# A change to a kernel

A Trainium2 kernel in raw Bass for eight cores. Each change is traced through the code before it is run; then its result is given, and at the end why.

## The inputs

The reference program's inputs, by name, type and shape, before any split over the cores:

~~~text
x: float32 [8, 64, 256]
ctx_768: float32 [8, 1601, 192]
L0_xattn_Wq: float32 [256, 1024]
L0_xattn_Wk: float32 [192, 1024]
L0_xattn_Wv: float32 [192, 1024]
L0_xattn_Wo: float32 [1024, 256]
L0_xattn_bo: float32 [256]
L0_attn_norm_w: float32 [256]
L0_attn_x_proj_w: float32 [144, 256]
L0_attn_dt_proj_w: float32 [256, 16]
L0_attn_dt_proj_b: float32 [256]
L0_attn_A_log: float32 [256, 64]
L0_attn_D: float32 [256]
L0_attn_out_proj_w: float32 [256, 256]
L0_ffn_weight: float32 [256, 256]
L0_ffn_bias: float32 [256]
~~~

## The kernel

This version passes the check below. Parts that the changes do not touch are left out, as marked.

~~~python
from contextlib import ExitStack
import numpy as np
import concourse.bass as bass
import concourse.mybir as mybir
F32 = mybir.dt.float32
F32R = mybir.dt.float32r
I32 = mybir.dt.int32
ALU = mybir.AluOpType
ACT = mybir.ActivationFunctionType
AX = mybir.AxisListType
P = 128
NCORES = 8
NQ, DM = 64, 256
NK, DC = 1601, 192
HEADS, DH = 16, 64
INNER = HEADS * DH
PAIRS = INNER // P
DT = DC - P
STATE, RANK = 64, 16
LN_EPS, RMS_EPS = 1e-5, 1e-6
FP6_MAX, FP6_BLOCK, SCALE_FLOOR = 7.5, 32, 1e-30
ROUND = 1.5 * 2.0 ** 23
KT = -(-NK // P)
KLAST = NK - (KT - 1) * P
NKP = NK + NK % 2
NG = 4
GROUPS = [(-(-KT * g // NG), -(-KT * (g + 1) // NG) - -(-KT * g // NG)) for g in range(NG)]
CHUNKS = [(k * P, min(n * P, NK - k * P)) for k, n in GROUPS]
RH, RW = DC + 2, 2 * DC + 2
PARTS = [(0, 32), (32, 32)]
NP = len(PARTS)
LAST = NP - 1
TILES = HEADS * NQ // P
TILE_PART = [p for p, (_, n) in enumerate(PARTS) for _ in range(HEADS * n // P)]
FIRST_TILE = [HEADS * q0 // P for q0, _ in PARTS]
LAST_TILE = [HEADS * (q0 + n) // P - 1 for q0, n in PARTS]
HEADS_IN = [P // n for _, n in PARTS]
RUNS = []
# ... lines 39 to 43 left out
NS = [512 // n for _, n in PARTS]
SG = [STATE // s for s in NS]
NCH = [2 * s for s in SG]
CH0 = [sum(NCH[:p]) for p in range(NP)]
BC_LOADS = 2
NLAST = PARTS[LAST][1]
K3 = 3 * NLAST
QGROUPS = HEADS // 4
EARLY_Q = -(-HEADS_IN[0] // 4)
Q_BATCHES = [(0, EARLY_Q), (EARLY_Q, EARLY_Q + 1), (EARLY_Q + 1, QGROUPS)]
WARM_UP = 11
PT_BUFS = 4
def tile_groups_needed(t):
    p = TILE_PART[t]
    return -(-HEADS_IN[p] * (t - FIRST_TILE[p] + 1) // 4)
STAGES = {"project": [24], "rc_rep": [24], "b_low": [24], "rs": [25], "dt_bias": [26],
          "dt": [27], "dtx": [27], "dta": [28, 28, 28, 28, 29, 30, 30, 31], "b_diag": [28, 28, 28, 28],
          "dtx_cols": [28], "dtx_low": [28], "decay": [29, 29, 30, 30, 31], "u": [29], "scan": [30]}
POOL_BY_TURNS = [f"{name} {i}" for i in range(4) for name in ("dta", "b_diag")]
TIMETABLE = [(step, k, i, name) for k, (name, at) in enumerate(STAGES.items()) for i, step in enumerate(at)]
TIMETABLE = sorted((step, POOL_BY_TURNS.index(f"{name} {i}") if f"{name} {i}" in POOL_BY_TURNS else -1 if k < 7 else 99, k, i, name)
                   for step, k, i, name in TIMETABLE)
WDT_STEP, XB_STEP = 13, 9
LATE_QK = {4 + k: EARLY_Q + 1 + k for k in range(QGROUPS - EARLY_Q - 1)}
WO_STEPS, OP_STEP = (6, 9), 14
FWQ_STEPS = [step for step in range(7, 4 * TILES) if step % 4 != 2]
def at_step(step):
    return [(0, name, i) for when, _, _, i, name in TIMETABLE if when == step]
def misc_turns():
    turns = []
    for step in range(4 * TILES):
        t, c = step // 4, step % 4
        if t >= 2 and c == 2:
            turns.append(("o", t - 2))
        if t >= 2 and c == 3:
            turns += [("ao", t - 2), ("out", t - 2)]
        for name, when in (("wdt", WDT_STEP), ("xb", XB_STEP), ("project", STAGES["project"][0])):
            if step == when:
                turns.append((name, 0))
    return turns + [("o", TILES - 2), ("ao", TILES - 2), ("out", TILES - 2), ("out", TILES - 1)]
MISC_TURNS = misc_turns()
def dta_on_act(p, i):
    return p == LAST and i in (6, 7)
def dta_on_pool(p, i):
    return not dta_on_act(p, i)
def gate_on_dve(p, i):
    return p == LAST and i >= 4
def chunks_done(where, p, i, yes):
    n = sum(where(pp, ii) == yes for pp in range(p) for ii in range(NCH[pp]))
    return n + sum(where(p, ii) == yes for ii in range(i + 1))
def key_rows(kt):
    return P if kt < KT - 1 else KLAST
def build_program():
    nc = bass.Bass("TRN2", target_bir_lowering=False)
    def din(name, shape):
        return nc.dram_tensor(name, shape, F32, kind="ExternalInput").ap()
# ... lines 100 to 107 left out
    out_d = nc.dram_tensor("out", [NQ, DM], F32, kind="ExternalOutput").ap()
    bc_scratch = nc.dram_tensor("bc_scratch", [P * NQ], F32, kind="Internal").ap()
    es = ExitStack()
    def sb(name, shape, dt=F32):
        return es.enter_context(nc.sbuf_tensor(name, shape, dt))
    def sem(name):
        return es.enter_context(nc.semaphore(name))
# ... lines 115 to 123 left out
    norm_c, dtb_c, D_c = cols[:, 0:2], cols[:, 2:4], cols[:, 4:6]
# ... lines 125 to 142 left out
    NMAX = max(n for _, n in PARTS)
# ... lines 144 to 148 left out
    bc = [sb("bc" + i, [P, n]) for i, n in per_part]
    zdt0 = sb("zdt_part0", [P, 2, PARTS[0][1]])
    sp = [sb("sp" + i, [P, 2, n]) for i, n in per_part]
    dt_ = [sb("dt" + i, [P, 2, n]) for i, n in per_part]
# ... lines 153 to 157 left out
    decay_buf = [sb(f"decay{p}", [P, 2 * STATE * n]) for p, (_, n) in enumerate(PARTS)]
    state_buf = [sb(f"state{p}", [P, 2 * STATE * n]) for p, (_, n) in enumerate(PARTS)]
    bcr_buf = sb("bcr", [P, 2 * STATE * NMAX])
    def scan_view(bufs, p):
        return bufs[p][:].rearrange("p (h s q) -> p h s q", h=2, s=STATE)
    dA = [scan_view(decay_buf, p) for p in range(NP)]
    hs = [scan_view(state_buf, p) for p in range(NP)]
    after_pv = rows[0:K3, :, :].rearrange("p k d -> p (k d)")
    spare = state_buf[LAST]
    b_diag = [[v.rearrange("p (s q) -> p s q", q=NLAST) for v in both] for both in (
        [q[0:K3, k, 0:512] for q in (qpH, qpL) for k in range(2)],
        [after_pv[:, 512 * g:512 * (g + 1)] for g in range(SG[LAST])])]
    b_split = [qpL[0:K3, 0, 512:512 + STATE], after_pv[:, 2048:2048 + STATE]]
    dtx_cols = [qpH[0:K3, 0, 512:512 + 2 * P], after_pv[:, 2112:2112 + 2 * P]]
    rc3, dtx = ([v.rearrange("p (h r q) -> p h r q", h=2, r=3) for v in both] for both in (
        (spare[:, 512:512 + 2 * K3], oraw[:, 2 * STATE:2 * STATE + 2 * K3]),
        (spare[:, 1024:1024 + 2 * K3], prob[:, 1024:1024 + 2 * K3])))
    seed = oraw[:, 0:2 * STATE].rearrange("p (h s) -> p h s", h=2)
    bcr = [(ct[:].bitcast(F32) if p == LAST else bcr_buf)[:, 0:2 * STATE * n].rearrange("p (w s q) -> p w s q", w=2, s=STATE)
           for p, (_, n) in enumerate(PARTS)]
    HW = DM // 2
    fq = [prob[:, HW * i:HW * (i + 1)] for i in range(5)]
    fscale, finv = (sb(n, [P, HW // FP6_BLOCK]) for n in ("fscale", "finv"))
    fsq = prob[:, HW * 5:HW * 6]
    fsum, fve, flog, fguess, fnew = (sb(n, [P, 1]) for n in ("fsum", "fve", "flog", "fguess", "fnew"))
    fqT = sb("fqT", [P, 2, NQ])
    out_sb, out_mean = xb, sb("out_mean", [NQ, 1])
    st, mv, ve0 = sb("st", [NQ, 6]), sb("mv", [NQ, 2]), sb("ve0", [NQ, 1])
    x0log, x0guess, x0rs = (sb(n, [NQ, 1]) for n in ("x0log", "x0guess", "x0rs"))
    xst, xmv = sb("xst", [NQ, 6]), sb("xmv", [NQ, 2])
    wq = decay_buf[0][:, 0:2048].rearrange("p (j k c) -> p j k c", j=QGROUPS, k=2)
    wk = decay_buf[1][:, 0:2048].rearrange("p (j m c) -> p j m c", j=QGROUPS, m=2)
    ctA, ctB = state_buf[0][:, 0:NK], state_buf[1][:, 0:NK]
    raw = bcr_buf[:, 0:KT * DC].rearrange("p (k d) -> p k d", k=KT)
    qd = bcr_buf[:, KT * DC:KT * DC + INNER].rearrange("p (m c) -> p m c", m=PAIRS)
    xp_dt, dtwT = (bcr_buf[0:RANK, KT * DC + INNER + DM * k:KT * DC + INNER + DM * k + DM] for k in range(2))
    fw_tmp = [decay_buf[1][:, 2048 + 2 * DM * i:2048 + 2 * DM * (i + 1)] for i in range(4)]
    bank = [es.enter_context(nc.psum_tensor(f"bank{i}", [P, 512], F32)) for i in range(8)]
    o_bank, misc = bank[6], bank[7]
    Q_BANK, QP_BANK = [bank[4], bank[5], bank[4]], [bank[6 + j % 2] for j in range(QGROUPS)]
    bc_ps = [(bank[0] if p == LAST else misc)[:, 0:n] for p, (_, n) in enumerate(PARTS)]
    z_ps = [(bank[2] if p == LAST else misc)[:, n:3 * n].rearrange("p (h q) -> p h q", h=2) for p, (_, n) in enumerate(PARTS)]
    ms_ps = [misc[:, 3 * n:4 * n] for _, n in PARTS]
    bT_ps = [bank[5][0:K3, 0:STATE] if p == LAST else misc[0:K3, P:P + STATE] for p in range(NP)]
    dtxT_ps = [(bank[0] if p == LAST else misc)[0:K3, 2 * P:4 * P] for p in range(NP)]
    def ps_pair(b, k):
        return b[:, P + 2 * NLAST * k:P + 2 * NLAST * (k + 1)].rearrange("p (h q) -> p h q", h=2)
    rguess1 = ps_pair(misc, 0)
    xw1, xD1 = (ps_pair(bank[0], k) for k in range(2))
    red_ps = [[bank[2 * h][:, 0:256] if p == LAST else bank[1][:, 256 * h:256 * h + 256] for h in range(2)] for p in range(NP)]
    fw_ps, c_ps, out_ps, var_ps, fT_ps = bank[3], bank[4], bank[5], bank[6], bank[1]
    mean_ps = bank[0][0:NQ, 3 * P:3 * P + 1]
    u_ps = [[misc if i == 0 else bank[3] if i % 2 else bank[6] for i in range(NCH[0])],
            [(misc, bank[6], bank[3])[i % 3] for i in range(NCH[LAST])]]
    s_x, s_xb, s_vec = sem("x_loaded"), sem("residual_loaded"), sem("vectors_loaded")
    s_wq = [sem(f"wq_loaded{j}") for j in range(QGROUPS)]
    s_wk = [sem(f"wk_loaded{j}") for j in range(QGROUPS)]
    s_ct = [sem(f"ctx_columns_loaded{c}") for c in range(NG)]
    s_raw = [sem(f"ctx_rows_loaded{g}") for g in range(NG)]
    s_wv, s_wo, s_small, s_fw = (sem(n) for n in ("wv_loaded", "wo_loaded", "small_weights_loaded", "ffn_weight_loaded"))
    s_id0, s_ident, s_const, s_cleared = sem("ident_cleared"), sem("ident_ready"), sem("constants_ready"), sem("constants_cleared")
    s_ve, s_guess, s_x0 = sem("x_variance"), sem("x_rsqrt_guess"), sem("x_normalized")
    s_x0T, s_xT0 = sem("x_transposed"), sem("x_columns_ready")
    s_q, s_qdA, s_qdD = sem("q_summed"), sem("q_low_placed"), sem("q_high_placed")
    s_qp, s_qpH, s_qpL = sem("qprime_summed"), sem("qprime_high"), sem("qprime_low")
    s_ctH, s_ctL, s_ctTh, s_ctT = sem("ctx_high"), sem("ctx_low"), sem("ctx_tail_high"), sem("ctx_tail")
    s_rowH, s_rowL = sem("rows_high"), sem("rows_low")
    s_wdt_mm = sem("dt_weight_summed")
    s_expA, s_negA = sem("exp_a_log"), sem("neg_a")
# ... lines 227 to 233 left out
    s_misc, s_last_oT, s_last_ao = sem("misc_bank_read"), sem("last_oT_copied"), sem("last_ao_copied")
    s_op, s_sq, s_bcp, s_ms, s_zp, s_var, s_var1, s_rsq = (sem(n) for n in (
        "out_projected", "squared", "bc_projected", "mean_square", "dt_projected", "variances", "rms_variance", "rsqrt_guess"))
    s_bc, s_bcst, s_sp = (sem(n) for n in (
        "bc_ready", "bc_stored", "softplus_log"))
    s_z, s_xD, s_dt, s_dtx = ([sem(f"{n}_part{p}") for p in range(NP)] for n in ("dt_folded", "skip_ready", "dt_ready", "dt_x_ready"))
    s_cr = [[sem(f"c_loaded{p}_{k}") for k in range(BC_LOADS)] for p in range(NP)]
    s_decay0 = sem("first_decays_cleared")
    s_dtaP, s_dA, s_dAx = sem("dta_ready_pool"), sem("decay_ready"), sem("state_decay_ready")
    s_rc3 = sem("residual_repeated")
    s_bT, s_bH, s_bL = sem("b_transposed"), sem("b_high"), sem("b_low")
    s_bd, s_xwA = sem("b_spread"), sem("scaled_residual_ready")
    s_dxT, s_dxH, s_dxL = sem("dtx_transposed"), sem("dtx_high"), sem("dtx_low")
    s_seed0, s_seed1, s_seed, s_u = sem("seed_exponent"), sem("seed_decay"), sem("seed_ready"), sem("u_summed")
    s_scan = [sem(f"scan_done_part{p}") for p in range(NP)]
# ... lines 249 to 255 left out
    def wait(eng, s, value):
        if value > 0:
            eng.wait_ge(s, value)
    def linker(eng, s):
        count = [0]
        def mark(ins):
            count[0] += 1
            ins.then_inc(s, 1)
        def sync():
            eng.wait_ge(s, count[0])
        def link(ins):
            mark(ins)
            sync()
        return mark, sync, link
    def chunk(p, i):
        h, g = i // SG[p], i % SG[p]
        return h, g, slice(g * NS[p], (g + 1) * NS[p])
    def tokens(p):
        return slice(PARTS[p][0], PARTS[p][0] + PARTS[p][1])
    def dta_done(p, i):
        return s_dtaP, chunks_done(dta_on_pool, p, i, True)
    def gate_done(p, i):
        on = gate_on_dve(p, i)
        return (s_gD if on else s_gP), chunks_done(gate_on_dve, p, i, on)
    def pt_of(t, g):
        return bank[4 + g % 2] if t < TILES - 1 or g < 2 else bank[g - 2]
    def oT_of(t):
        return misc if t < TILES - 1 else bank[4]
    def o_of(t):
        return o_bank if t < TILES - 1 else bank[2]
    def ao_of(t):
        return misc if t < TILES - 1 else bank[5]
    act_states = [NS[LAST] * i + k for i in range(NCH[LAST]) if dta_on_act(LAST, i) for k in range(NS[LAST])]
    ACT_STATES = [act_states[3 * i:3 * i + 3] if i < 5 else act_states[15:] for i in range(6)]
    def decay_done(p, i):
        if dta_on_act(p, i):
            return s_dAx, act_states.index(NS[p] * i + NS[p] - 1) + 1
        return s_dA, sum(not dta_on_act(pp, ii) for pp in range(p + 1) for ii in range(NCH[pp] if pp < p else i + 1))
    def misc_turn(name, k):
        return MISC_TURNS.index((name, k))
    def qprime_columns(q, j, run):
        p0, count, n = run
        c0 = HEADS * PARTS[p0][0]
        return q[:, :, c0:c0 + HEADS * n * count].rearrange("p k (r c) -> p k r c", r=count)[:, :, :, 4 * n * j:4 * n * (j + 1)]
    def qprime_bank(j, run):
        p0, count, n = run
        c0 = 4 * PARTS[p0][0]
        return QP_BANK[j][:].rearrange("p (k c) -> p k c", k=2)[:, :, c0:c0 + 4 * n * count].rearrange(
            "p k (r c) -> p k r c", r=count)
    def dta(eng, p, i):
        h, g, s = chunk(p, i)
        n = PARTS[p][1] - 1
        return eng.tensor_tensor(dA[p][:, h, s, 1:], dt_[p][:, h, 1:].unsqueeze(1).broadcast_to([P, NS[p], n]),
                                 negA[:, h, s].unsqueeze(2).broadcast_to([P, NS[p], n]), ALU.mult)
    def b_spread(eng, p, g):
        s = slice(g * NS[p], (g + 1) * NS[p])
        return eng.tensor_tensor(b_diag[p][g], b_split[p][:, s].bitcast(F32).unsqueeze(2).broadcast_to([K3, NS[p], NLAST]),
                                 same_token[:].unsqueeze(1).broadcast_to([K3, NS[p], NLAST]), ALU.mult)
    def by_block(v):
        return v.rearrange("p (k e) -> p k e", e=FP6_BLOCK)
    def spread(v, p):
        return v.unsqueeze(1).broadcast_to([P, 2, PARTS[p][1]])
    QUANT_OPS = 13
# ... lines 319 to 351 left out
    with es, nc.Block() as block:
        @block.sync
        def _(sp_):
            sp_.dma_start(x0[:], x_d).then_inc(s_x, 16)
            def load_q(j):
                sp_.dma_start(wq[:, j], wq_d[j]).then_inc(s_wq[j], 16)
                sp_.dma_start(wk[:, j], wk_d[j]).then_inc(s_wk[j], 16)
            def load_columns(c):
                c0, n = CHUNKS[c]
                sp_.dma_start(ctA[:, c0:c0 + n], ctxT_d[0:P, c0:c0 + n]).then_inc(s_ct[c], 16)
                sp_.dma_start(ctB[:, c0:c0 + n], ctxT_d[P:P + 2 * DT, c0:c0 + n]).then_inc(s_ct[c], 16)
            def load_rows(g):
                k0, n = GROUPS[g]
                full = n if k0 + n < KT else n - 1
                src = ctx_d[k0 * P:(k0 + full) * P, :].rearrange("(k p) d -> p k d", k=full)
                sp_.dma_start(raw[:, k0:k0 + full, :], src).then_inc(s_raw[g], 16)
                if full < n:
                    sp_.dma_start(raw[0:KLAST, KT - 1, :], ctx_d[(KT - 1) * P:NK, :]).then_inc(s_raw[g], 16)
# ... lines 370 to 387 left out
            for p, (q0, n) in enumerate(PARTS):
                sp_.wait_ge(s_bc, p + 1)
                mine = bc_scratch[P * q0:P * (q0 + n)]
                sp_.dma_start(mine.rearrange("(s q) -> s q", q=n)[STATE:P], bc[p][STATE:P, :]).then_inc(s_bcst, 16)
                sp_.wait_ge(s_rowL, NG)
                sp_.wait_ge(s_qp, QGROUPS)
# ... lines 394 to 405 left out
        def _(pool):
# ... lines 407 to 440 left out
            link(pool.tensor_tensor(same_token[:], ident[0:K3, 0:NLAST], ident[0:K3, NLAST:2 * NLAST], ALU.add))
            pool.tensor_tensor(same_token[:], same_token[:], ident[0:K3, 2 * NLAST:K3], ALU.add).then_inc(s_const, 1)
            half = PAIRS // len(WO_STEPS)
            for k in range(len(WO_STEPS)):
# ... lines 445 to 448 left out
            pool.wait_ge(s_wmean, len(WO_STEPS) + 2)
            pool.tensor_tensor(opc[:], opT[:], op_mean[:].unsqueeze(2).broadcast_to([P, 2, DM]), ALU.subtract).then_inc(s_opc, 1)
            def tail(p, name, i):
                n = PARTS[p][1]
                rs0, rs1 = rs[p][:, 0, :], rs[p][:, 1, :]
                if name == "project":
                    pool.wait_ge(s_qpL, QGROUPS * len(RUNS))
                    pool.wait_ge(s_ctL, NG)
                    pool.memset(dA[0][:, :, :, 0], 0.0).then_inc(s_decay0, 1)
                    pool.wait_ge(s_sq, 1)
                    pool.tensor_tensor(xw0[:], rc[:, :, tokens(p)], norm_c[:].unsqueeze(2).broadcast_to([P, 2, n]), ALU.mult)
                    mark(pool.tensor_tensor(xD[p][:], rc[:, :, tokens(p)], D_c[:].unsqueeze(2).broadcast_to([P, 2, n]), ALU.mult))
                if name == "rs":
                    tmp, out, guess, v = rnew[:, :, 0:n], rs[p][:], rguess[:, :, 0:n], ve[:, :, 0:n]
                    pool.wait_ge(s_rsq, 1)
                    link(pool.tensor_tensor(tmp, guess, guess, ALU.mult))
                    link(pool.tensor_tensor(tmp, tmp, v, ALU.mult))
                    link(pool.tensor_scalar(tmp, tmp, -0.5, 1.5, ALU.mult, ALU.add))
                    link(pool.tensor_tensor(out, tmp, guess, ALU.mult))
                if name == "dt_bias":
                    pool.wait_ge(s_misc, misc_turn("project", p) + 1)
                    link(pool.tensor_tensor(zdt0[:], zdt0[:], spread(rs1, p), ALU.mult))
                    pool.tensor_tensor(zdt0[:], zdt0[:], dtb_c[:].unsqueeze(2).broadcast_to([P, 2, n]), ALU.add).then_inc(s_z[p], 1)
                    mark(pool.tensor_tensor(wsq0[:], rs1, rs1, ALU.mult))
                    link(pool.tensor_tensor(rms0[:], ve[:, 1, 0:n], rs1, ALU.mult))
                    mark(pool.tensor_tensor(xw0[:], xw0[:], spread(wsq0[:], p), ALU.mult))
                    link(pool.tensor_tensor(rms0[:], rms0[:], rs0, ALU.mult))
                    pool.tensor_tensor(xD[p][:], xD[p][:], spread(rms0[:], p), ALU.mult).then_inc(s_xD[p], 1)
                if name == "dt":
                    pool.wait_ge(s_sp, 1)
                    pool.tensor_tensor(dt_[p][:], dt_[p][:], sp[p][:], ALU.add).then_inc(s_dt[p], 1)
                if name == "dtx":
                    pool.wait_ge(s_dt[p], 1)
                    sync()
                    pool.tensor_tensor(dtx[p], xw0[:].unsqueeze(2).broadcast_to([P, 2, 3, n]),
                                       dt_[p][:].unsqueeze(2).broadcast_to([P, 2, 3, n]), ALU.mult).then_inc(s_dtx[p], 1)
                if name in ("dta", "gate"):
                    h, g, s = chunk(p, i)
                if name == "b_diag":
                    pool.wait_ge(s_const, 2)
                    pool.wait_ge(s_bL, p + 1)
                    b_spread(pool, p, i).then_inc(s_bd, 1)
                if name == "seed_decay":
                    pool.wait_ge(s_o, TILES)
                    pool.wait_ge(s_dt[p], 1)
                    pool.wait_ge(s_negA, 1)
                    pool.tensor_tensor(seed, dt_[p][:, :, 0:1].broadcast_to([P, 2, STATE]), negA[:], ALU.mult).then_inc(s_seed0, 1)
                if name == "seed":
                    pool.wait_ge(s_seed1, 1)
                    pool.wait_ge(s_scan[p - 1], SG[p - 1] * (i + 1))
                    pool.tensor_tensor(seed[:, i], seed[:, i], hs[p - 1][:, i, :, PARTS[p - 1][1] - 1], ALU.mult).then_inc(s_seed, 1)
                if name == "dta" and dta_on_pool(p, i):
                    pool.wait_ge(s_dt[p], 1)
                    pool.wait_ge(s_negA, 1)
                    dta(pool, p, i).then_inc(s_dtaP, 1)
                if name == "gate":
                    pool.wait_ge(s_scan[p], i + 1)
                    pool.wait_ge(s_cr[p][g * BC_LOADS // SG[p]], 16)
                    pool.tensor_tensor(dA[p][:, h, s], hs[p][:, h, s], bcr[p][:, 1, s, :], ALU.mult).then_inc(s_gP, 1)
# ... lines 508 to 531 left out
        def _(act):
# ... lines 533 to 537 left out
            act.wait_ge(s_x0T, 1)
            act.activation(xT0[:].rearrange("p h q -> p (h q)"), bank[5][:, 0:2 * NQ], ACT.Copy).then_inc(s_xT0, 1)
            def place_q(batch):
                b, (j0, j1) = Q_BANK[batch], Q_BATCHES[batch]
                act.wait_ge(s_q, j1)
                act.wait_ge(s_cleared, 1)
                act.activation(qd[0:DH, 2 * j0:2 * j1, 0:NQ],
                               b[0:DH, 0:P * (j1 - j0)].rearrange("p (m q) -> p m q", q=NQ),
                               ACT.Copy, scale=DH ** -0.5).then_inc(s_qdA, j1 - j0)
            def qprime_high(j):
                act.wait_ge(s_qp, j + 1)
                for run in RUNS:
                    act.activation(qprime_columns(qpH, j, run), qprime_bank(j, run), ACT.Copy).then_inc(s_qpH, 1)
            def columns_tail(c):
                c0, n = CHUNKS[c]
                act.wait_ge(s_ct[c], 32)
                act.activation(ctT[:, c0:c0 + n], ctB[:, c0:c0 + n], ACT.Copy).then_inc(s_ctTh, 1)
            def rows_high(g):
                k0, n = GROUPS[g]
                full = n if k0 + n < KT else n - 1
                act.wait_ge(s_raw[g], 16 * (1 + (full < n)))
                last = act.activation(rows[:, k0:k0 + full, 0:DC], raw[:, k0:k0 + full, :], ACT.Copy)
                if full < n:
                    last = act.activation(rows[0:KLAST, KT - 1, 0:DC], raw[0:KLAST, KT - 1, :], ACT.Copy)
                last.then_inc(s_rowH, 1)
            def exp_of_chunk(t, c):
                c0, n = CHUNKS[c]
                act.wait_ge(s_nmax, t + 1)
                wait(act, s_pt, NG * (t - 1) + c + 1)
                act.activation(prob[:, c0:c0 + n], bank[c][:, 0:n], ACT.Exp,
                               bias=nmax[:, t % 2:t % 2 + 1]).then_inc(s_exp, 1)
            def high_of_group(t, g):
                k0, n = GROUPS[g]
                i = NG * t + g
                act.wait_ge(s_pt, i + 1)
                wait(act, s_pv, i + 1 - PT_BUFS)
                act.activation(ptH[i % PT_BUFS][:, 0:n, :], pt_of(t, g)[:, 0:n * P].rearrange("p (n q) -> p n q", n=n),
                               ACT.Copy).then_inc(s_ptH, 1)
            def copy_o(t):
                act.wait_ge(s_pv, NG * (t + 1))
                wait(act, s_o, t)
                act.activation(oraw[:], o_bank[:, 0:RW], ACT.Copy).then_inc(s_oraw, 1)
            def copy_oT(t):
                act.wait_ge(s_oT, t + 1)
                act.activation(oT[:, 0, :], oT_of(t)[:, 0:P], ACT.Copy)
                act.activation(oT[0:DT, 1, :], oT_of(t)[0:DT, P:2 * P], ACT.Copy).then_inc(
                    s_misc if t < TILES - 1 else s_last_oT, 1)
            def copy_ao(t):
                p = TILE_PART[t]
                m0 = (t - FIRST_TILE[p]) * HEADS_IN[p] // 2
                act.wait_ge(s_ao, t + 1)
                act.activation(ao[:, m0:m0 + HEADS_IN[p] // 2, tokens(p)],
                               ao_of(t)[:, 0:DH].rearrange("p (m q) -> p m q", q=PARTS[p][1]), ACT.Copy).then_inc(
                                   s_misc if t < TILES - 1 else s_last_ao, 1)
            def act_decays(batch):
                act.wait_ge(s_dt[LAST], 1)
                act.wait_ge(s_negA, 1)
                for k in ACT_STATES[batch]:
                    h, g, s = chunk(LAST, k // NS[LAST])
                    s0 = s.start + k % NS[LAST]
                    act.activation(dA[LAST][:, h, s0, 1:], dt_[LAST][:, h, 1:], ACT.Exp,
                                   scale=negA[:, h, s0:s0 + 1]).then_inc(s_dAx, 1)
            def tail(p, name, i):
                n = PARTS[p][1]
                x = rc[:, :, tokens(p)]
                if name == "rc_rep":
                    if p < LAST:
                        act.wait_ge(s_sq, 1)
                        act.wait_ge(s_ctT, NG)
                    act.activation(rc3[p], x.unsqueeze(2).broadcast_to([P, 2, 3, n]), ACT.Copy).then_inc(s_rc3, 1)
                if name == "square":
                    act.wait_ge(s_misc, misc_turn("out", LAST_TILE[p]) + 1)
                    act.activation(sq[:, :, 0:n], x, ACT.Square).then_inc(s_sq, 1)
                if name == "rsqrt":
                    act.wait_ge(s_var, p + 1)
                    guess = rguess1 if p == LAST else rguess[:, :, 0:n]
                    link(act.activation(rlog[:, :, 0:n], ve[:, :, 0:n], ACT.Ln))
                    act.activation(guess, rlog[:, :, 0:n], ACT.Exp, scale=-0.5).then_inc(s_rsq, 1)
                if name == "scale":
                    act.wait_ge(s_bc, NP)
                    for scaled, by in ((xw1, norm_c), (xD1, D_c)):
                        for h in range(2):
                            act.activation(scaled[:, h], rc[:, h, tokens(p)], ACT.Copy, scale=by[:, h:h + 1]).then_inc(s_xwA, 1)
                if name == "softplus":
                    act.wait_ge(s_z[p], 1)
                    z = z_ps[p] if p == LAST else zdt0[:]
                    link(act.activation(sp[p][:], z, ACT.Abs))
                    if p < LAST:
                        act.activation(dt_[p][:], z, ACT.Relu)
                    link(act.activation(sp[p][:], sp[p][:], ACT.Exp, scale=-1.0))
                    act.activation(sp[p][:], sp[p][:], ACT.Ln, bias=one_c[:]).then_inc(s_sp, 1)
                if name == "b_high":
                    act.wait_ge(s_bT, p + 1)
                    if p < LAST:
                        act.wait_ge(s_var, p + 1)
                    if p == LAST:
                        act.wait_ge(s_pv, NG * TILES)
                    act.activation(b_split[p], bT_ps[p], ACT.Copy).then_inc(s_bH, 1)
                if name == "seed_decay":
                    act.wait_ge(s_seed0, 1)
                    act.activation(seed, seed, ACT.Exp).then_inc(s_seed1, 1)
                if name == "dtx_low":
                    act.wait_ge(s_dxT, p + 1)
                    act.activation(dtx_cols[p], dtxT_ps[p], ACT.Copy).then_inc(s_dxH, 1)
                if name == "decay" and not dta_on_act(p, i):
                    h, g, s = chunk(p, i)
                    act.wait_ge(*dta_done(p, i))
                    act.activation(dA[p][:, h, s, 1:], dA[p][:, h, s, 1:], ACT.Exp).then_inc(s_dA, 1)
                if name == "fw":
                    act.wait_ge(s_fwT, 1)
                    act.activation(wdT[:].rearrange("p h d -> p (h d)"), fw_ps[:], ACT.Copy).then_inc(s_wdT, 1)
                if name == "ffn_quant":
                    act.wait_ge(s_fv, 1)
                    act.activation(fsq[:], c_ps[:, 0:HW], ACT.Square, accum_out=fsum[:]).then_inc(s_fss, 1)
                    act.wait_ge(s_fve, 1)
                    link(act.activation(flog[:], fve[:], ACT.Ln))
                    act.activation(fguess[:], flog[:], ACT.Exp, scale=-0.5).then_inc(s_frsq, 1)
                if name == "ffn_transpose":
                    act.wait_ge(s_fT, 1)
                    act.activation(fqT[:].rearrange("p h q -> p (h q)"), fT_ps[:, 0:P], ACT.Copy).then_inc(s_fqT, 1)
# ... lines 658 to 663 left out
            for t in range(TILES):
                for c in range(NG):
# ... lines 666 to 721 left out
                    if step == XB_STEP:
                        act.wait_ge(s_xbt, 1)
                        act.activation(xbT[:].rearrange("p h q -> p (h q)"), misc[:, 0:2 * NQ], ACT.Copy).then_inc(s_misc, 1)
            for c in range(1, NG):
                exp_of_chunk(TILES - 1, c)
# ... lines 727 to 750 left out
        def _(dve):
# ... lines 752 to 754 left out
            link(dve.bn_aggr(mv[:], st[:]))
            dve.tensor_scalar(ve0[:], mv[:, 1:2], LN_EPS, None, ALU.add).then_inc(s_ve, 1)
            dve.wait_ge(s_guess, 1)
            def newton(tmp, out, guess, v):
                link(dve.scalar_tensor_tensor(tmp, guess, -0.5, v, ALU.mult, ALU.mult))
                link(dve.tensor_tensor(tmp, tmp, guess, ALU.mult))
                link(dve.scalar_tensor_tensor(out, tmp, 1.5, guess, ALU.add, ALU.mult))
            newton(x0rs[:], x0rs[:], x0guess[:], ve0[:])
            dve.tensor_scalar(x0[:], x0[:], mv[:, 0:1], x0rs[:], ALU.subtract, ALU.mult).then_inc(s_x0, 1)
            def place_q(batch):
                b, (j0, j1) = Q_BANK[batch], Q_BATCHES[batch]
                dve.wait_ge(s_q, j1)
                dve.wait_ge(s_cleared, 1)
                dve.tensor_scalar(qd[DH:P, 2 * j0:2 * j1, NQ:P],
                                  b[DH:P, 0:P * (j1 - j0)].rearrange("p (m q) -> p m q", q=NQ),
                                  DH ** -0.5, None, ALU.mult).then_inc(s_qdD, j1 - j0)
            def qprime_low(j):
                dve.wait_ge(s_qpH, (j + 1) * len(RUNS))
                for run in RUNS:
                    dve.tensor_tensor(qprime_columns(qpL, j, run), qprime_bank(j, run),
                                      qprime_columns(qpH, j, run).bitcast(F32), ALU.subtract).then_inc(s_qpL, 1)
            def columns(c):
                c0, n = CHUNKS[c]
                dve.wait_ge(s_ct[c], 32)
                dve.tensor_copy(ctH[:, c0:c0 + n], ctA[:, c0:c0 + n]).then_inc(s_ctH, 1)
                dve.wait_ge(s_ctH, c + 1)
                dve.tensor_tensor(ctL[:, c0:c0 + n], ctA[:, c0:c0 + n], ctH[:, c0:c0 + n].bitcast(F32),
                                  ALU.subtract).then_inc(s_ctL, 1)
            def chunk_max(t, c):
                _, n = CHUNKS[c]
                dve.wait_ge(s_scores, NG * t + c + 1)
                ins = dve.tensor_reduce(cmax[:, t % 2, c:c + 1], bank[c][:, 0:n], AX.X, ALU.max)
                if c == NG - 1:
                    link(ins)
                    wait(dve, s_exp, NG * (t - 1))
                    dve.tensor_reduce(nmax[:, t % 2:t % 2 + 1], cmax[:, t % 2, :], AX.X, ALU.max,
                                      negate=True).then_inc(s_nmax, 1)
            def low_of_group(t, g):
                k0, n = GROUPS[g]
                i = NG * t + g
                dve.wait_ge(s_ptH, i + 1)
                dve.tensor_tensor(ptL[i % PT_BUFS][:, 0:n, :], pt_of(t, g)[:, 0:n * P].rearrange("p (n q) -> p n q", n=n),
                                  ptH[i % PT_BUFS][:, 0:n, :].bitcast(F32), ALU.subtract).then_inc(s_ptL, 1)
            def normalize_o(t, k):
# ... lines 799 to 808 left out
                if k == 2:
                    dve.wait_ge(s_norm, 2 * t + 2)
                    wait(dve, s_oT, t)
                    dve.scalar_tensor_tensor(osb[:], o[:, 0:DC], rinv[:], olow[:], ALU.mult, ALU.add).then_inc(s_o, 1)
            def add_out(t):
                p = TILE_PART[t]
                n, x = PARTS[p][1], rc[:, :, tokens(p)]
                if t == 0:
                    dve.wait_ge(s_misc, misc_turn("xb", 0) + 1)
                dve.wait_ge(s_op, t + 1)
                before = xbT[:, :, tokens(p)] if t == FIRST_TILE[p] else x
                dve.tensor_tensor(x, misc[:, 0:2 * n].rearrange("p (h q) -> p h q", h=2), before, ALU.add).then_inc(s_misc, 1)
                if t == LAST_TILE[0]:
                    dve.wait_ge(s_misc, misc_turn("out", t) + 1)
                    dve.tensor_tensor(sq[:, :, 0:n], x, x, ALU.mult).then_inc(s_sq, 1)
            def fw_step(k):
                if k == 0:
                    dve.wait_ge(s_fw, 16)
                    dve.wait_ge(s_qp, QGROUPS)
                    dve.wait_ge(s_cleared, 1)
                else:
                    dve.wait_ge(s_fwq, k)
                quantize_op(dve, k, fw[:], *fw_tmp, fw_scale[:], fw_inv[:], fw[:]).then_inc(s_fwq, 1)
            def tail(p, name, i):
                n = PARTS[p][1]
                tok = tokens(p)
                rs0, rs1 = rs[p][:, 0, :], rs[p][:, 1, :]
                if name == "project":
                    dve.wait_ge(s_bcp, p + 1)
                    if p < LAST:
                        dve.wait_ge(s_zp, p + 1)
                    dve.tensor_copy(bc[p][STATE:P, :], bc_ps[p][STATE:P, :]).then_inc(s_bc, 1)
                    dve.wait_ge(s_ms, p + 1)
                    if p == LAST:
                        dve.wait_ge(s_dt[0], 1)
                    dve.tensor_scalar(ve[:, 1, 0:n], ms_ps[p], 1.0 + RMS_EPS, RMS_EPS * LN_EPS, ALU.mult, ALU.add).then_inc(s_var1, 1)
                    dve.tensor_scalar(ve[:, 0, 0:n], ms_ps[p], LN_EPS, None, ALU.add).then_inc(s_var, 1)
                if name == "b_low":
                    low = slice(2 * NLAST, K3)
                    dve.wait_ge(s_bH, p + 1)
                    dve.tensor_tensor(b_split[p][low], bT_ps[p][low], b_split[p][low].bitcast(F32), ALU.subtract).then_inc(s_bL, 1)
                    if p < LAST:
                        dve.tensor_copy(zdt0[:], z_ps[p]).then_inc(s_misc, 1)
                if name == "rs" and p == LAST:
                    dve.wait_ge(s_rsq, p + 1)
                    dve.wait_ge(s_var, p + 1)
                    dve.wait_ge(s_var1, p + 1)
                    newton(rnew[:, :, 0:n], rs[p][:], rguess1, ve[:, :, 0:n])
                if name == "dt_bias" and p == LAST:
                    dve.wait_ge(s_zp, p + 1)
                    link(dve.tensor_tensor(z_ps[p], z_ps[p], spread(rs1, p), ALU.mult))
                    dve.tensor_tensor(z_ps[p], z_ps[p], dtb_c[:].unsqueeze(2).broadcast_to([P, 2, n]), ALU.add).then_inc(s_z[p], 1)
                    dve.wait_ge(s_xwA, 4)
                    mark(dve.tensor_tensor(xw1, xw1, spread(rs1, p), ALU.mult))
                    link(dve.tensor_tensor(xD1, xD1, spread(ve[:, 1, 0:n], p), ALU.mult))
                    mark(dve.tensor_tensor(xw1, xw1, spread(rs1, p), ALU.mult))
                    link(dve.tensor_tensor(xD1, xD1, spread(rs1, p), ALU.mult))
                    dve.tensor_tensor(xD[p][:], xD1, spread(rs0, p), ALU.mult).then_inc(s_xD[p], 1)
                if name == "dt" and p == LAST:
                    dve.wait_ge(s_sp, p + 1)
                    dve.wait_ge(s_z[p], 1)
                    dve.scalar_tensor_tensor(dt_[p][:], z_ps[p], 0.0, sp[p][:], ALU.max, ALU.add).then_inc(s_dt[p], 1)
                if name == "dtx" and p == LAST:
                    dve.wait_ge(s_dt[p], 1)
                    sync()
                    dve.tensor_tensor(dtx[p], xw1.unsqueeze(2).broadcast_to([P, 2, 3, n]),
                                      dt_[p][:].unsqueeze(2).broadcast_to([P, 2, 3, n]), ALU.mult).then_inc(s_dtx[p], 1)
                if name in ("scan", "gate"):
                    h, g, s = chunk(p, i)
                if name == "dtx_low":
                    low = slice(NLAST, 2 * NLAST)
                    dve.wait_ge(s_dxH, p + 1)
                    dve.tensor_tensor(dtx_cols[p][low], dtxT_ps[p][low], dtx_cols[p][low].bitcast(F32), ALU.subtract).then_inc(s_dxL, 1)
                if name == "scan":
                    dve.wait_ge(*decay_done(p, i))
                    if i == 0:
                        dve.wait_ge(s_decay0, p + 1)
                    dve.wait_ge(s_u, CH0[p] + i + 1)
                    flat = hs[p][:, h, s, :].rearrange("p s q -> p (s q)")
                    dve.tensor_tensor_scan(out=flat, data0=dA[p][:, h, s, :].rearrange("p s q -> p (s q)"), data1=u_ps[p][i][:],
                                           initial=0.0, op0=ALU.mult, op1=ALU.add).then_inc(s_scan[p], 1)
                if name == "gate":
                    dve.wait_ge(s_scan[p], i + 1)
                    dve.wait_ge(s_cr[p][g * BC_LOADS // SG[p]], 16)
                    dve.tensor_tensor(dA[p][:, h, s], hs[p][:, h, s], bcr[p][:, 1, s, :], ALU.mult).then_inc(s_gD, 1)
                if name == "bank":
                    dve.wait_ge(s_red, 2 * p + (i + 1 if p == LAST else 2))
                    mark(dve.tensor_reduce(ysum[p][:, i, :], red_ps[p][i].rearrange("p (k q) -> p q k", q=n), AX.X, ALU.add))
                if name == "mean":
                    dve.wait_ge(s_mean, 1)
                    mark(dve.tensor_tensor(out_mean[:], mean_ps, xmv[:, 0:1], ALU.add))
                if name == "y":
                    sync()
                    dve.tensor_tensor(yT[:, :, tok], ysum[p][:], spread(rs1, p), ALU.mult).then_inc(s_y, 1)
                if name == "ffn_quant":
                    def q(k):
                        return quantize_op(dve, k, c_ps[:, 0:HW], fq[0], fq[1], fq[2], fq[3], fscale[:], finv[:], fq[4], fnew[:])
# ... lines 906 to 915 left out
                    dve.wait_ge(s_fvar, 1)
                    dve.tensor_scalar(fve[:], var_ps[:, 0:1], LN_EPS, None, ALU.add).then_inc(s_fve, 1)
                    sync()
                    mark(q(7))
# ... lines 920 to 929 left out
                if name == "ffn_out":
                    dve.wait_ge(s_fo, 1)
                    dve.scalar_tensor_tensor(out_sb[:], out_ps[0:NQ, 0:DM], out_mean[:], bias_r[:], ALU.add, ALU.add).then_inc(s_sum, 1)
            place_q(0)
            for c in range(NG // 2):
# ... lines 935 to 940 left out
            for t in range(TILES):
                for c in range(NG):
# ... lines 943 to 962 left out
                    if step == XB_STEP - 2:
                        dve.wait_ge(s_xb, 16)
                        dve.wait_ge(s_vec, 16 * 3)
                        link(dve.tensor_tensor(xb[:], xb[:], bo_r[:], ALU.add))
                        link(dve.bn_stats(xst[:], xb[:]))
                        link(dve.bn_aggr(xmv[:], xst[:]))
# ... lines 969 to 973 left out
                    if step in FWQ_STEPS[:QUANT_OPS]:
                        fw_step(FWQ_STEPS.index(step))
                    for p, name, i in at_step(step):
                        tail(p, name, i)
            tail(0, "scan", 1)
            low_of_group(TILES - 1, 0)
            low_of_group(TILES - 1, 1)
            for k in range(3):
                normalize_o(TILES - 2, k)
            low_of_group(TILES - 1, 2)
            low_of_group(TILES - 1, 3)
            tail(0, "scan", 2)
            tail(0, "scan", 3)
            for k in range(3):
                normalize_o(TILES - 1, k)
            tail(0, "scan", 4)
            add_out(TILES - 2)
            add_out(TILES - 1)
            tail(0, "scan", 5)
            for name in ("project", "b_low", "rs", "dt_bias", "dt", "dtx"):
                tail(LAST, name, 0)
            tail(0, "scan", 6)
            tail(LAST, "dtx_low", 0)
            tail(LAST, "scan", 0)
            tail(0, "scan", 7)
            tail(LAST, "scan", 1)
            tail(LAST, "scan", 2)
            tail(LAST, "scan", 3)
            tail(LAST, "scan", 4)
            tail(LAST, "mean", 0)
            for i in range(5, 8):
                tail(LAST, "scan", i)
            for i in range(4, 8):
                tail(LAST, "gate", i)
            for i in range(2):
                tail(0, "bank", i)
            tail(0, "y", 0)
            for i in range(2):
                tail(LAST, "bank", i)
            tail(LAST, "y", 0)
            tail(LAST, "ffn_quant", 0)
            tail(LAST, "ffn_out", 0)
        @block.tensor
        def _(pe):
            pe.wait_ge(s_ident, 1)
            for _ in range(WARM_UP):
                pe.matmul(misc[:, 0:P], ident[:], ident[:], start=True, stop=True)
            pe.wait_ge(s_x0, 1)
            for k in range(2):
                last = pe.transpose(bank[5][:, NQ * k:NQ * k + NQ], x0[:, P * k:P * k + P], ident[0:NQ, 0:NQ])
            last.then_inc(s_x0T, 1)
            pe.wait_ge(s_xT0, 1)
            def project_q(batch):
                b, (j0, j1) = Q_BANK[batch], Q_BATCHES[batch]
                for j in range(j0, j1):
                    pe.wait_ge(s_wq[j], 16)
                    for m in range(2):
                        c = P * (j - j0) + NQ * m
                        o = b[:, c:c + NQ]
                        pe.matmul(o, wq[:, j, 0, P * m:P * m + P], xT0[:, 0, :], start=True, stop=False)
                        last = pe.matmul(o, wq[:, j, 1, P * m:P * m + P], xT0[:, 1, :], start=False, stop=True)
                last.then_inc(s_q, j1 - j0)
# ... lines 1036 to 1050 left out
            def scores(t, c):
# ... lines 1052 to 1062 left out
                H, L = ([q[:, k, P * t:P * t + P] for k in range(2)] for q in (qpH, qpL))
# ... lines 1064 to 1074 left out
            def transpose_group(t, g):
                k0, n = GROUPS[g]
                pe.wait_ge(s_exp, NG * t + g + 1)
                if t < TILES - 1 or g < 2:
                    wait(pe, s_ptL, NG * t + g - 1)
                for k in range(n):
                    m = key_rows(k0 + k)
                    last = pe.transpose(pt_of(t, g)[0:m, k * P:k * P + P], prob[:, (k0 + k) * P:(k0 + k) * P + m], ident[:])
                last.then_inc(s_pt, 1)
# ... lines 1084 to 1104 left out
            def transpose_o(t):
                pe.wait_ge(s_o, t + 1)
                if t < TILES - 1:
                    wait(pe, s_misc, misc_turn("o", t))
                if t == TILES - 3:
                    pe.wait_ge(s_scan[0], 1)
                pe.transpose(oT_of(t)[:, 0:P], osb[:, 0:P], ident[:])
                pe.transpose(oT_of(t)[0:DT, P:2 * P], osb[:, P:DC], ident[:]).then_inc(s_oT, 1)
# ... lines 1113 to 1122 left out
                def head(k):
                    c = ((t - FIRST_TILE[p]) * HEADS_IN[p] + k) * DH
                    o = ao_of(t)[DH * (k % 2):DH * (k % 2) + DH, n * (k // 2):n * (k // 2) + n]
                    return slice(c, c + DH), o, slice(n * k, n * k + n)
# ... lines 1127 to 1146 left out
            def tail(p, name, i):
                n = PARTS[p][1]
                tok = tokens(p)
                if name == "project":
# ... lines 1151 to 1153 left out
                    for k in range(2):
                        last = pe.matmul(bc_ps[p][STATE:P, :], xpT[:, k, STATE:P], rc[:, k, tok], start=k == 0, stop=k == 1)
                    last.then_inc(s_bcp, 1)
                    pe.wait_ge(s_sq, p + 1)
                    for k in range(2):
# ... lines 1159 to 1180 left out
                if name == "rows":
                    pe.wait_ge(s_bL, NP)
                    for h in range(2):
                        pe.matmul(c_ps[NQ * h:NQ * h + NQ, 0:HW], rc[:, h, :], ident[:], start=True, stop=False)
                        pe.matmul(out_ps[0:NQ, HW * h:HW * h + HW], rc[:, h, :], ident[:], start=h == 0, stop=False)
                if name == "mean":
                    pe.wait_ge(s_dxL, NP)
                    for m in range(PAIRS):
                        last = pe.matmul(mean_ps, ao[:, m, :], wo_mean[:, m:m + 1], start=m == 0, stop=m == PAIRS - 1)
# ... lines 1190 to 1217 left out
                if name == "reduce":
# ... lines 1219 to 1223 left out
                    if p == LAST and i == half[0]:
                        pe.wait_ge(s_dtx[p], 1)
                        pe.wait_ge(s_dxL, NP)
                    pe.wait_ge(*gate_done(p, i))
                    for s0 in range(s.start, s.stop, per):
# ... lines 1229 to 1235 left out
                if name == "y_proj":
                    pe.wait_ge(s_opc, 1)
                    pe.wait_ge(s_y, NP)
                    for h in range(2):
                        for f in range(2):
# ... lines 1241 to 1358 left out
    def halves(w):
        w = np.asarray(w)
        return w.reshape(2, P, -1).transpose(1, 0, 2)
# ... lines 1362 to 1387 left out
~~~

## The check

Each version is built for the chip and then run in the instruction-level simulator with its race detector on. The run must end, and the outputs must be finite and agree with the reference within bounds. A version can fail by a data race, a semaphore race, a deadlock, NaN or inf, wrong values, a read of memory that it has not written, or a refusal by the build. The simulator fills memory that was never written with NaN and refuses most reads of bytes that still belong to an earlier tile.

## Change 1, to the kernel above

~~~diff
--- before.py
+++ after.py
@@ -199,10 +199,10 @@
     z_ps = [(bank[2] if p == LAST else misc)[:, n:3 * n].rearrange("p (h q) -> p h q", h=2) for p, (_, n) in enumerate(PARTS)]
     ms_ps = [misc[:, 3 * n:4 * n] for _, n in PARTS]
     bT_ps = [bank[5][0:K3, 0:STATE] if p == LAST else misc[0:K3, P:P + STATE] for p in range(NP)]
-    dtxT_ps = [(bank[0] if p == LAST else misc)[0:K3, 2 * P:4 * P] for p in range(NP)]
+    dtxT_ps = [(bank[2] if p == LAST else misc)[0:K3, 2 * P:4 * P] for p in range(NP)]
     def ps_pair(b, k):
         return b[:, P + 2 * NLAST * k:P + 2 * NLAST * (k + 1)].rearrange("p (h q) -> p h q", h=2)
-    rguess1 = ps_pair(misc, 0)
+    rguess1, zabs1 = (ps_pair(misc, k) for k in range(2))
     xw1, xD1 = (ps_pair(bank[0], k) for k in range(2))
     red_ps = [[bank[2 * h][:, 0:256] if p == LAST else bank[1][:, 256 * h:256 * h + 256] for h in range(2)] for p in range(NP)]
     fw_ps, c_ps, out_ps, var_ps, fT_ps = bank[3], bank[4], bank[5], bank[6], bank[1]
@@ -620,10 +620,13 @@
                             act.activation(scaled[:, h], rc[:, h, tokens(p)], ACT.Copy, scale=by[:, h:h + 1]).then_inc(s_xwA, 1)
                 if name == "softplus":
                     act.wait_ge(s_z[p], 1)
-                    z = z_ps[p] if p == LAST else zdt0[:]
-                    link(act.activation(sp[p][:], z, ACT.Abs))
-                    if p < LAST:
-                        act.activation(dt_[p][:], z, ACT.Relu)
+                    if p == LAST:
+                        for h in range(2):
+                            mark(act.activation(sp[p][:, h], zabs1[:, h], ACT.Abs, bias=dtb_c[:, h:h + 1]))
+                        sync()
+                    else:
+                        link(act.activation(sp[p][:], zdt0[:], ACT.Abs))
+                        act.activation(dt_[p][:], zdt0[:], ACT.Relu)
                     link(act.activation(sp[p][:], sp[p][:], ACT.Exp, scale=-1.0))
                     act.activation(sp[p][:], sp[p][:], ACT.Ln, bias=one_c[:]).then_inc(s_sp, 1)
                 if name == "b_high":
@@ -834,15 +837,18 @@
                 tok = tokens(p)
                 rs0, rs1 = rs[p][:, 0, :], rs[p][:, 1, :]
                 if name == "project":
-                    dve.wait_ge(s_bcp, p + 1)
                     if p < LAST:
+                        dve.wait_ge(s_bcp, p + 1)
                         dve.wait_ge(s_zp, p + 1)
-                    dve.tensor_copy(bc[p][STATE:P, :], bc_ps[p][STATE:P, :]).then_inc(s_bc, 1)
+                        dve.tensor_copy(bc[p][STATE:P, :], bc_ps[p][STATE:P, :]).then_inc(s_bc, 1)
                     dve.wait_ge(s_ms, p + 1)
                     if p == LAST:
                         dve.wait_ge(s_dt[0], 1)
                     dve.tensor_scalar(ve[:, 1, 0:n], ms_ps[p], 1.0 + RMS_EPS, RMS_EPS * LN_EPS, ALU.mult, ALU.add).then_inc(s_var1, 1)
                     dve.tensor_scalar(ve[:, 0, 0:n], ms_ps[p], LN_EPS, None, ALU.add).then_inc(s_var, 1)
+                    if p == LAST:
+                        dve.wait_ge(s_bcp, p + 1)
+                        dve.tensor_copy(bc[p][STATE:P, :], bc_ps[p][STATE:P, :]).then_inc(s_bc, 1)
                 if name == "b_low":
                     low = slice(2 * NLAST, K3)
                     dve.wait_ge(s_bH, p + 1)
@@ -856,17 +862,18 @@
                     newton(rnew[:, :, 0:n], rs[p][:], rguess1, ve[:, :, 0:n])
                 if name == "dt_bias" and p == LAST:
                     dve.wait_ge(s_zp, p + 1)
-                    link(dve.tensor_tensor(z_ps[p], z_ps[p], spread(rs1, p), ALU.mult))
-                    dve.tensor_tensor(z_ps[p], z_ps[p], dtb_c[:].unsqueeze(2).broadcast_to([P, 2, n]), ALU.add).then_inc(s_z[p], 1)
+                    dve.tensor_tensor(zabs1, z_ps[p], spread(rs1, p), ALU.mult).then_inc(s_z[p], 1)
+                    mark(dve.tensor_tensor(z_ps[p], z_ps[p], spread(rs1, p), ALU.mult))
                     dve.wait_ge(s_xwA, 4)
-                    mark(dve.tensor_tensor(xw1, xw1, spread(rs1, p), ALU.mult))
+                    link(dve.tensor_tensor(xw1, xw1, spread(rs1, p), ALU.mult))
+                    mark(dve.tensor_tensor(z_ps[p], z_ps[p], dtb_c[:].unsqueeze(2).broadcast_to([P, 2, n]), ALU.add))
+                    link(dve.tensor_tensor(xw1, xw1, spread(rs1, p), ALU.mult))
+                if name == "skip":
                     link(dve.tensor_tensor(xD1, xD1, spread(ve[:, 1, 0:n], p), ALU.mult))
-                    mark(dve.tensor_tensor(xw1, xw1, spread(rs1, p), ALU.mult))
                     link(dve.tensor_tensor(xD1, xD1, spread(rs1, p), ALU.mult))
                     dve.tensor_tensor(xD[p][:], xD1, spread(rs0, p), ALU.mult).then_inc(s_xD[p], 1)
                 if name == "dt" and p == LAST:
                     dve.wait_ge(s_sp, p + 1)
-                    dve.wait_ge(s_z[p], 1)
                     dve.scalar_tensor_tensor(dt_[p][:], z_ps[p], 0.0, sp[p][:], ALU.max, ALU.add).then_inc(s_dt[p], 1)
                 if name == "dtx" and p == LAST:
                     dve.wait_ge(s_dt[p], 1)
@@ -992,8 +999,9 @@
             tail(0, "scan", 5)
             for name in ("project", "b_low", "rs", "dt_bias", "dt", "dtx"):
                 tail(LAST, name, 0)
+            tail(LAST, "skip", 0)
+            tail(LAST, "dtx_low", 0)
             tail(0, "scan", 6)
-            tail(LAST, "dtx_low", 0)
             tail(LAST, "scan", 0)
             tail(0, "scan", 7)
             tail(LAST, "scan", 1)
~~~

### Trace

1. The hunks, in order.
 - Allocation: `dtxT_ps[LAST]` moves from bank 0 to bank 2, rows 0:96, columns 256:512. A new `zabs1` is misc columns 192:256; `rguess1` stays at misc 128:192.
 - ACT softplus: part 1 reads `zabs1` per half with `bias=dtb_c[:, h:h + 1]`, two marks and a sync.
 - DVE project: for part 1, the `bc` copy and its `s_bcp` wait go behind the two `ve` writes.
 - DVE dt_bias: `zabs1` takes the `s_z` increment, the `z_ps` and `xw1` ops are interleaved, and the `xD1` ops go to "skip". "dt" loses its `s_z` wait.
 - DVE order: skip and dtx_low now come before `tail(0, "scan", 6)`.

2. Sizes. PARTS are (0,32) and (32,32), so n = NLAST = 32, K3 = 96, NS = 16, SG = 4, NCH = 8, TILES = 8. In misc, `ms_ps` is 96:128, `rguess1` 128:192 and `zabs1` 192:256. In bank 2, `z_ps[1]` is 32:96 and `dtxT_ps[1]` 256:512. In bank 0, `bc_ps[1]` is 0:32, `xw1` 128:192, `xD1` 192:256 and `mean_ps` column 384. No bytes of these ranges overlap; between them, what remains is sharing of banks.

3. Is the value right? `zabs1 = z * rs1`, and ACT forms |zabs1 + dtb| for each half h. The old value was |z*rs1 + dtb|. DVE still builds z*rs1 + dtb in `z_ps[1]`, and "dt" takes max(z, 0) + sp. The arithmetic is the same up to rounding. ACTIVATE takes a [P,1] bias, and ScalarE may read fp32 in PSUM.

4. Does ACT read `dtb_c` before it is loaded? ACT waits `s_z[1] >= 1`, which DVE raises in `tensor_tensor(zabs1, ...)`. DVE passed `dve.wait_ge(s_vec, 16 * 3)` at step 7. The loads of `cols` are left out, but ACT also reads `norm_c` and `D_c` from that tensor in "scale". Any load that `s_vec` counts is ordered through DVE.

5. The ACT names `mark` and `sync`. Lines 533 to 537, where ACT's linker is bound, are left out; printed ACT code uses only `link`. The names cannot be confirmed there. If bound as on the other engines, two marks followed by sync wait on the full count, so both Abs writes are complete before Exp reads `sp[1]`.

6. DVE chain in dt_bias. The first op reads `z_ps` and writes `zabs1`. The second reads and rewrites `z_ps`: does it overwrite what the first still reads? The Trainium skill's VectorE page says the next op does not start until the pipe empties unless it goes unheld past the gap; that page warns about reads after writes. The first op's output is elsewhere, so the second needs no value from it; the overwrite of `z_ps` itself has no wait before it. Then `mark(z mult)`, the `s_xwA >= 4` wait and `link(xw1 mult)` follow. The link waits for the whole count, so the z multiply is complete before `mark(z add)`. The second `link(xw1 ...)` covers the add. Both read-after-write pairs on `z_ps` and `xw1` have a real wait between them.

7. Was the removed `s_z` wait in "dt" needed? It used to cover the final `z_ps` add. That add is now marked and waited for by the second xw1 link, before "dt" begins. `sp[1]` still has `s_sp >= 2`. This closes.

8. Operand rules. Each changed DVE tensor_tensor has one PSUM input (`z_ps`, `xw1` or `xD1`) and SBUF for the other; "dt" has `z_ps` and `sp`. All PSUM outputs are fp32. The limit of one PSUM tensor input is kept.

9. misc: who else is there while `zabs1` lives? `ms_ps` is read before `s_var` rises. ACT writes `rguess1` after that, and DVE reads it after `s_rsq >= 2`. The bc copy now running beside ACT's guess is in bank 0. While ACT reads `zabs1`, DVE works in banks 2 and 0. PE next uses misc for `u_ps[1][0]`; `u_ps[0][6]` is bank 6 and `u_ps[0][7]` is bank 3. The part-1 u needs `dtx_cols[1]`, which follows the chain Abs, `s_sp`, dt, `s_dtx`, `s_dxT`, `s_dxH`, `s_dxL`. Its wait is in left-out PE lines, but that chain is what its operand depends on.

10. Bank 2 with the transposes. The last DVE access to `z_ps` is "dt", and dtx waits `s_dt[1]` before raising `s_dtx[1]`. ACT copies after `s_dxT >= 2` and DVE subtracts after `s_dxH >= 2`. Skip meanwhile touches bank 0 only, which the bank move makes possible. `red_ps[1][1]` is bank 2 columns 0:256. It waits for `gate_done(1, 4)`, the first DVE gate, which is issued after dtx_low and all part-1 scans. This closes.

11. Bank 0 with skip. PE "mean" waits `s_dxL >= 2`; DVE issues dtx_low after skip, so the strict FIFO has skip finished by then. The part-1 reduce into bank 0 also waits `s_dxL >= NP` and `s_dtx`. With skip after dtx_low, the `s_dxL` wait alone would not cover it, but the list has skip first.

12. The bc move. ACT "scale" waits `s_bc >= 2`, so it cannot write bank 0 during the copy. PE raises `s_bcp` before its mean-square matmuls, so DVE waiting for `s_ms` first holds up nothing printed. Lines 1159 to 1180 are left out, and a wait on `s_bc` there cannot be judged. The DVE order gives `s_bc` = 1 then 2 still, and SP's wait for 2 is met.

13. Can dtx_low ahead of scan(0,6) lock up? It needs ACT's copy and PE's part-1 transposes. `u_ps[0][6]` in bank 6 needs scan(0,4), and `u_ps[0][7]` in bank 3 needs scan(0,5). Both scans are issued before project, so PE can fill both. Pool gate(0,6) waits `s_scan[0] >= 7`. A lock would require PE or ACT to place something depending on that gate or scan before the transposes or the copy. Their call orders are left out, and no printed line shows it. Part-1 u chunk 1 in bank 6 needs scan(0,6), but it also needs `s_dxL`, so it belongs behind dtx_low.

14. Does anything wait for `s_xD[1]` before skip? Skip depends only on `s_xwA`, already passed, and on DVE's own links. DVE reaches it after dtx, which needs dt and not xD. A waiter on ACT ahead of the softplus would be unseen; the use of `xD` belongs to the output sum.

15. Weighing. No printed line yields a fault. The riskiest new access is PE's write of bank 0 against the delayed `xD1` ops, closed by `s_dxL` with skip ahead of dtx_low. Next is `zabs1` in misc, closed by the chain from `s_sp` to `s_dxL`. The residual risk is a deadlock from the earlier dtx_low in the unseen PE and ACT orders. The forecast is a pass.

Verdict before the run: it passes the check (chance of passing: 77 in 100).

### Result

The version passed the check.

## Why change 1 passed

A near version failed with a data race:

~~~text
PsumBankConflict: PSUM bank conflict (core 0): Activation READ(bank7) and the earlier DVE READ(bank7) both use PSUM bank 7, partitions 64-95, and nothing orders them: the earlier instruction is DVE instruction #112 and engine Activation is only synchronized with DVE instructions through #111.
Prior Instruction I-973 : DVE TensorCopy out=[dt.float32@bc_part0_set+2048:[[32, 64], [1, 32]]] in=[dt.float32@bank7_set+32768:[[512, 64], [1, 32]]]  update:S[bc_ready]++1
Current Instruction I-534 : ACT Activation out=[dt.float32r@qpL_set+512:[[2048, 96], [1, 64]]] in=[dt.float32@bank7_set+128:[[512, 96], [1, 64]], 0, 1, 0] func=ActivationFunctionType.Copy  update:S[b_high]++1
~~~

From that version to this one:

~~~diff
--- before.py
+++ after.py
@@ -200,5 +200,5 @@
     ms_ps = [misc[:, 3 * n:4 * n] for _, n in PARTS]
     bT_ps = [bank[5][0:K3, 0:STATE] if p == LAST else misc[0:K3, P:P + STATE] for p in range(NP)]
-    dtxT_ps = [(bank[0] if p == LAST else misc)[0:K3, 2 * P:4 * P] for p in range(NP)]
+    dtxT_ps = [(bank[2] if p == LAST else misc)[0:K3, 2 * P:4 * P] for p in range(NP)]
     def ps_pair(b, k):
         return b[:, P + 2 * NLAST * k:P + 2 * NLAST * (k + 1)].rearrange("p (h q) -> p h q", h=2)
@@ -839,5 +839,7 @@
                 if name == "project":
                     if p < LAST:
+                        dve.wait_ge(s_bcp, p + 1)
                         dve.wait_ge(s_zp, p + 1)
+                        dve.tensor_copy(bc[p][STATE:P, :], bc_ps[p][STATE:P, :]).then_inc(s_bc, 1)
                     dve.wait_ge(s_ms, p + 1)
                     if p == LAST:
@@ -845,6 +847,7 @@
                     dve.tensor_scalar(ve[:, 1, 0:n], ms_ps[p], 1.0 + RMS_EPS, RMS_EPS * LN_EPS, ALU.mult, ALU.add).then_inc(s_var1, 1)
                     dve.tensor_scalar(ve[:, 0, 0:n], ms_ps[p], LN_EPS, None, ALU.add).then_inc(s_var, 1)
-                    dve.wait_ge(s_bcp, p + 1)
-                    dve.tensor_copy(bc[p][STATE:P, :], bc_ps[p][STATE:P, :]).then_inc(s_bc, 1)
+                    if p == LAST:
+                        dve.wait_ge(s_bcp, p + 1)
+                        dve.tensor_copy(bc[p][STATE:P, :], bc_ps[p][STATE:P, :]).then_inc(s_bc, 1)
                 if name == "b_low":
                     low = slice(2 * NLAST, K3)
~~~

Part 0 needs its `bc` copy finished before ACT reads the same bank. `bc_ps[0]` and `bT_ps[0]` both lie in misc (bank 7). The copy reads partitions 64 to 127 and ACT's "b_high" reads 0 to 95, so both touch 64-95. For part 0, ACT waits with `act.wait_ge(s_bT, p + 1)` and `if p < LAST: act.wait_ge(s_var, p + 1)`. The second wait covers only DVE instructions up to the one that raises `s_var`.

This version keeps `dve.tensor_copy(bc[p][STATE:P, :], ...)` under `if p < LAST:`, ahead of both `ve` writes, so `s_var` covers it. The near version issued it after `s_var` for both parts. Its message says so: the copy is DVE #112, and ACT is synchronized only through #111, which is likely the `s_var` instruction. Two reads suffice: the message reports it, and the Trainium skill's PSUM page counts reads against reads as a collision.

For part 1 the late copy is safe: `bc_ps[1]` is in bank 0, "b_high" reads bank 5, `rguess1` is in bank 7, and ACT's "scale" waits `s_bc` for NP before it writes bank 0. `dtxT_ps[1]` in bank 2 also keeps PE's transposes and their readers out of bank 0 while "skip" works there. The message shows no run of that second point.

On a chip. No chip run of this version is shown, and a pass in the simulator leaves that open.

The trace in hindsight. The forecast was right. Steps 9 and 12 decide the moved copy for part 1: bank 0 against ACT's guess in misc, then `s_bc` before "scale". Steps 10 and 11 close the bank move and "skip". The gap is part 0: the trace never tests the copy against "b_high" in misc, where `s_var` protects only a copy issued before it. Steps 5, 12, 13 and 14 rested partly on left-out lines: ACT's `mark` and `sync`, a possible PE wait on `s_bc`, the PE and ACT call orders, and waiters on `s_xD`. The pass settles these doubts for the simulator: the names are bound, and there is no lock.

To carry over. When a PSUM read is moved past a semaphore increment on its own queue, list for each part the other engines that rely on that increment and touch the same bank and quadrant, reads included. Parts placed in different banks may need different orders.
